# A change to a kernel

A Trainium2 kernel in raw Bass. Each change is traced through the code before it is run; then its result is given, and at the end why.

## The inputs

From the reference program:

~~~python
kernel_name = 'mk_recurrent_d4_jaxref_r8_c3e849'
~~~

The reference program's inputs, by name, type and shape:

~~~text
L0_attn_hidden_states: float32 [16, 256, 128]
L0_attn_alpha: float32 [1, 1, 128]
L0_attn_fc_w: float32 [128, 128]
L0_attn_fc_b: float32 [128]
L0_attn_fc_r_w: float32 [128, 128]
L0_attn_fc_r_b: float32 [128]
L0_attn_fc_i_w: float32 [128, 128]
L0_attn_fc_i_b: float32 [128]
L0_attn_fc_gate_w: float32 [128, 128]
L0_attn_fc_gate_b: float32 [128]
L0_attn_norm_w: float32 [128]
L0_attn_norm2_w: float32 [128]
L0_attn_mlp_gate_w: float32 [384, 128]
L0_attn_mlp_gate_b: float32 [384]
L0_attn_mlp_fc_w: float32 [384, 128]
L0_attn_mlp_fc_b: float32 [384]
L0_attn_out_w: float32 [128, 384]
L0_attn_out_b: float32 [128]
L0_ffn_wqkv: float32 [2, 128, 1536]
L0_ffn_q_scale: float32 [2, 64]
L0_ffn_k_scale: float32 [2, 64]
L0_ffn_wo: float32 [2, 512, 128]
L0_ffn_ln_g: float32 [2, 128]
L0_ffn_ln_b: float32 [2, 128]
L0_ffn_w1: float32 [2, 128, 682]
L0_ffn_b1: float32 [2, 682]
L0_ffn_w2: float32 [2, 341, 128]
L0_ffn_b2: float32 [2, 128]
L1_attn_w_attn: float32 [384, 128]
L1_attn_w_proj: float32 [128, 128]
L1_ffn_Wg: float32 [128, 8]
L1_ffn_bg: float32 [8]
L1_ffn_W1: float32 [8, 128, 512]
L1_ffn_b1: float32 [8, 512]
L1_ffn_W2: float32 [8, 512, 128]
L1_ffn_b2: float32 [8, 128]
L2_attn_Wqa: float32 [128, 64]
L2_attn_Wqb: float32 [64, 128]
L2_attn_Wkva: float32 [128, 32]
L2_attn_Wkvb: float32 [32, 64]
L2_attn_Wout: float32 [128, 128]
L2_attn_bout: float32 [128]
L2_ffn_W1: float32 [512, 128]
L2_ffn_b1: float32 [512]
L2_ffn_W2: float32 [128, 512]
L2_ffn_b2: float32 [128]
L3_attn_W_kv: float32 [128, 32]
L3_attn_g_kv: float32 [32]
L3_attn_W_kdec: float32 [32, 128]
L3_attn_W_vdec: float32 [32, 128]
L3_attn_W_q: float32 [128, 64]
L3_attn_W_qdec: float32 [64, 128]
L3_attn_W_krope: float32 [128, 512]
L3_attn_W_qrope: float32 [64, 512]
L3_attn_W_o: float32 [128, 128]
L3_ffn_w_freq_real: float32 [128, 128]
L3_ffn_w_freq_imag: float32 [128, 128]
L3_ffn_bias: float32 [128]
~~~

## The kernel

This version passes the check below. Parts that the changes do not touch are left out, as marked.

~~~python
from contextlib import ExitStack
import numpy as np
import concourse.bass as bass
from concourse import mybir
ALU = mybir.AluOpType
ACT = mybir.ActivationFunctionType
AX = mybir.AxisListType
F32 = mybir.dt.float32
BF16 = mybir.dt.bfloat16
I32, U32 = mybir.dt.int32, mybir.dt.uint32
P = 128
B, L = 16, 256
N = B * L
TILE = 512
NT = N // TILE
U = 4
H16, D8 = 16, 8
GW = 64
KEY_LAG, VALUE_LAG = 4, 6
ROUND = 3
RING = 4
H8, D64 = 8, 64
HID = 341
HCH = [(0, 128), (128, 128), (256, HID - 256)]
FCH = [(0, 128), (128, 128), (256, 128)]
NEXP, EH = 8, 512
BIG = -1e30
CREDIT = 3
def const_cast():
    i = np.arange(P)
    ident = np.eye(P)
# ... lines 32 to 40 left out
    parts = [("ident", ident), ("causal_q", causal), ("causal_k", causal.T), ("local_q0", local_q0),
# ... lines 42 to 49 left out
def const_local_rope():
    half = np.arange(0, D64, 2, dtype=np.float32)
# ... lines 52 to 54 left out
    base = (half.astype(np.float64) + 0.4 * D64) / (1.4 * D64)
# ... lines 56 to 78 left out
def const_alibi():
# ... lines 80 to 88 left out
    rows = np.stack([hi, mid, lo]).reshape(3, -1)
    ones = np.ones_like(rows)
    return np.concatenate([ones, -rows], 0), np.concatenate([rows, ones], 0)
def widths(parts):
    at, where = 0, {}
    for name, n in parts:
        where[name] = (at, n)
        at += n
    return where, at
CAST = widths([(n, a.shape[1]) for n, a in const_cast()])
CONF = widths([(n, a.shape[1]) for n, a in const_f32()])
DH = [d * 1 + h * D8 for d in range(D8) for h in range(H16)]
W_L0A = widths([("fc", P), ("fr", P), ("fi", P), ("gate", P), ("mg", 3 * P), ("mf", 3 * P), ("mo", 3 * P), ("fc_b", 1),
                ("fr_b", 1), ("fi_b", 1), ("gate_b", 1), ("norm", 1), ("norm2", 1), ("alpha", 1), ("mo_b", 1),
                ("mg_b", 3), ("mf_b", 3)])
W_L0F = widths([("wq", 512), ("wk", 512), ("wv", 512), ("wo", 512), ("w1", 2 * HID),
# ... lines 105 to 112 stand in the diff
W_L3 = widths([("wkv", 32), ("gkv", 1), ("kd", P), ("vd", P), ("qT", P), ("qd", P), ("qr", 512), ("kr", 512), ("wo", P),
               ("cos", 4 * L), ("sin", 4 * L), ("dc", P), ("ds", P), ("dsn", P), ("dcm", P), ("dsm", P), ("fr", P),
               ("fi", P), ("fb", 1)])
def pack(tile, where):
    def part(name, lo=0, n=None, rows=P):
        at, width = where[name]
        n = width - lo if n is None else n
        return tile[0:rows, at + lo:at + lo + n]
    return part
class Core:
    pass
def at_least(eng, sem, value):
    if isinstance(value, int) and value <= 0:
        return
    eng.wait_ge(sem, value)
# ... lines 128 to 131 left out
        for lag, stage in stages:
            if 0 <= i - lag < NT:
                stage(i - lag)
def layer_norm(k, call, src, dst, shift=False, affine=None, gate=None):
    nc, s = k.nc, k.s
    base = call * NT
    cols = lambda t: slice(t * TILE, (t + 1) * TILE)
    with ExitStack() as ctx:
# ... lines 140 to 142 left out
        hs = ctx.enter_context(nc.sbuf_tensor(f"ln_hs{call}", [P, U, TILE], F32)) if shift else None
        block = ctx.enter_context(nc.Block())
        if shift or gate is not None:
            @block.gpsimd
            def _(pool):
                if shift:
                    rows = hs[64:128, :, :].rearrange("p u (b l) -> p (u b) l", l=L)
                    nc.gpsimd.memset(rows[:, :, 0:1], 0.0).then_inc(s.ln_zero, 1)
                    pool.wait_ge(s.ln_zero, k.shifts + 1)
                for t in range(NT):
                    if shift:
                        pool.wait_ge(s.ln_free, base + t + 1)
# ... lines 155 to 160 left out
        def _(pe):
            def centre(t):
                pe.wait_ge(s.ln_free, base + t + 1)
# ... lines 164 to 171 left out
            def variance(t):
                pe.wait_ge(s.ln_squared, base + t + 1)
# ... lines 174 to 177 left out
        def _(act):
# ... lines 179 to 181 left out
            def square(t):
                act.wait_ge(s.ln_centred, base + t + 1)
                nc.scalar.activation(sq[:, t % U, :], k.ps[:, t % U, :], ACT.Square).then_inc(s.ln_squared, 1)
            def rsqrt(t):
                act.wait_ge(s.ln_var, base + t + 1)
                nc.scalar.activation(rs[:, t % U, :], k.ps[:, U + t % U, :], ACT.Abs_reciprocal_sqrt, bias=k.eps5[:, 0:1]
                                     ).then_inc(s.ln_rstd, 1)
            def square_root(t):
                act.wait_ge(s.ln_rstd, base + t + 1)
# ... lines 191 to 193 left out
        def _(dve):
# ... lines 195 to 201 left out
            def shifted(t):
                if shift:
                    dve.wait_ge(s.ln_free, base + t + 1)
# ... lines 205 to 207 left out
            def exact(t):
                u = t % U
                dve.wait_ge(s.ln_rstd2, base + t + 1)
                nc.vector.scalar_tensor_tensor(out=y2[:, u, :], in0=k.ps[:, U + u, :], scalar=1e-5, in1=y2[:, u, :],
                                               op0=ALU.add, op1=ALU.mult).then_inc(s.ln_vy2, 1)
                dve.wait_ge(s.ln_vy2, base + t + 1)
                nc.vector.scalar_tensor_tensor(out=rs[:, u, :], in0=y2[:, u, :], scalar=-3.0, in1=rs[:, u, :],
                                               op0=ALU.add, op1=ALU.mult).then_inc(s.ln_exact, 1)
                dve.wait_ge(s.ln_exact, base + t + 1)
                nc.vector.scalar_tensor_tensor(out=dst[:, cols(t)], in0=rs[:, u, :], scalar=-0.5, in1=k.ps[:, u, :],
                                               op0=ALU.mult, op1=ALU.mult).then_inc(s.ln_free, 1)
                if affine:
                    dve.wait_ge(s.ln_free, base + U + t + 1)
# ... lines 221 to 225 left out
def rms_norm(k, call, src, dst, weight, rows=P, mean="mean", before=None):
    nc, s = k.nc, k.s
    base = call * NT
    cols = lambda t: slice(t * TILE, (t + 1) * TILE)
    with ExitStack() as ctx:
# ... lines 231 to 234 left out
        block = ctx.enter_context(nc.Block())
        x = lambda t: k.ps[0:rows, t % U, :] if before else src[:, cols(t)]
        @block.tensor
        def _(pe):
            def product(t):
                if before:
                    pe.wait_ge(s.rms_free, base + t + 1)
                    nc.tensor.matmul(k.ps[0:rows, t % U, :], before[0], before[1][:, cols(t)], start=True, stop=True
                                     ).then_inc(s.rms_product, 1)
            def square_mean(t):
                pe.wait_ge(s.rms_squared, base + t + 1)
                nc.tensor.matmul(k.ps[0:rows, U + t % U, :], k.cf(mean, rows=rows, n=rows), sq[0:rows, t % U, :],
                                 start=True, stop=True).then_inc(s.rms_mean, 1)
            norm_steps(pe, (0, product), (1, square_mean))
        @block.scalar
        def _(act):
            def square(t):
                act.wait_ge(s.rms_free, base + t + 1)
                if before:
                    act.wait_ge(s.rms_product, t + 1)
                nc.scalar.activation(sq[0:rows, t % U, :], x(t), ACT.Square).then_inc(s.rms_squared, 1)
            def rsqrt(t):
                act.wait_ge(s.rms_mean, base + t + 1)
                nc.scalar.activation(rs[0:rows, t % U, :], k.ps[0:rows, U + t % U, :], ACT.Abs_reciprocal_sqrt,
                                     bias=k.eps6[0:rows, 0:1]).then_inc(s.rms_rstd, 1)
            def square_root(t):
                act.wait_ge(s.rms_rstd, base + t + 1)
                nc.scalar.activation(y2[0:rows, t % U, :], rs[0:rows, t % U, :], ACT.Square).then_inc(s.rms_rstd2, 1)
            norm_steps(act, (0, square), (2, rsqrt), (2, square_root))
        @block.vector
        def _(dve):
            nc.vector.tensor_scalar(wh[0:rows, :], weight, -0.5, None, ALU.mult).then_inc(s.rms_weight, 1)
            dve.wait_ge(s.rms_weight, call + 1)
            def exact(t):
                u = t % U
                dve.wait_ge(s.rms_rstd2, base + t + 1)
                nc.vector.scalar_tensor_tensor(out=y2[0:rows, u, :], in0=k.ps[0:rows, U + u, :], scalar=1e-6,
                                               in1=y2[0:rows, u, :], op0=ALU.add, op1=ALU.mult).then_inc(s.rms_vy2, 1)
# ... lines 273 to 282 left out
    base = call * NT
# ... lines 284 to 287 left out
        block = ctx.enter_context(nc.Block())
# ... lines 289 to 360 left out
def recurrent_mixer(k, w, work):
    nc, s = k.nc, k.s
    XN, S, Y = k.XN, k.S, k.Y
# ... lines 364 to 367 left out
    sp = outer.enter_context(nc.sbuf_tensor("mix_sp", [P, 6], F32))
    with ExitStack() as ctx:
        ig = ctx.enter_context(nc.sbuf_tensor("mix_i", [P, 2, TILE], F32))
        block = ctx.enter_context(nc.Block())
        @block.tensor
        def _(pe):
            with pe.Fori(0, NT // 2) as turn:
                i = turn * 2
                for u in range(2):
                    pe.wait_ge(s.mix_used, i + u + 1)
                    for n, name in enumerate(("fr", "fi", "fc")):
                        nc.tensor.matmul(k.ps[:, 2 * n + u, :], w(name), Hb[:, tok(i + u)], start=True, stop=True
                                         ).then_inc(s.mix_product, 1)
        @block.scalar
        def _(act):
            nc.scalar.activation(sp[:, 0:1], w("alpha"), ACT.Abs).then_inc(s.sp_step, 1)
            act.wait_ge(s.sp_step, 1)
            nc.scalar.activation(sp[:, 1:2], sp[:, 0:1], ACT.Exp, scale=-1.0).then_inc(s.sp_step, 1)
            act.wait_ge(s.sp_step, 2)
            nc.scalar.activation(sp[:, 2:3], sp[:, 1:2], ACT.Ln, bias=k.cf("ones", n=1)).then_inc(s.sp_step, 1)
            with act.Fori(0, NT // 2) as turn:
                i = turn * 2
                for u in range(2):
                    act.wait_ge(s.mix_product, 3 * (i + u) + 2)
                    nc.scalar.activation(R[:, tok(i + u)], k.ps[:, u, :], ACT.Sigmoid, bias=w("fr_b"))
                    nc.scalar.activation(ig[:, u, :], k.ps[:, 2 + u, :], ACT.Sigmoid, bias=w("fi_b")
                                         ).then_inc(s.mix_sigmoid, 1)
# ... lines 395 to 412 left out
        block = ctx.enter_context(nc.Block())
        @block.tensor
        def _(pe):
            for t in range(NT):
                nc.tensor.matmul(k.ps[:, t, :], w("gate"), Hb[:, t * TILE:(t + 1) * TILE], start=True, stop=True
                                 ).then_inc(s.gate_product, 1)
# ... lines 419 to 433 left out
        def _(pool):
            for c in range(NC):
                cols = slice(c * 2 * TILE, (c + 1) * 2 * TILE)
                pool.wait_ge(s.decay, c + 1)
                nc.gpsimd.tensor_tensor(a2[:, c, :], R[:, cols], R[:, cols], ALU.mult).then_inc(s.decay2, 1)
            for t in range(NT):
                cols = slice(t * TILE, (t + 1) * TILE)
                pool.wait_ge(s.gated, t + 1)
                nc.gpsimd.tensor_tensor(Uv[:, cols], Uv[:, cols], XN[:, cols], ALU.add).then_inc(s.hs2, 1)
# ... lines 443 to 475 left out
def live(i, lag):
    return not isinstance(i, int) or 0 <= i - lag < B
# ... lines 478 to 480 left out
LA_VALUE_LAG, LA_RING = 1, 2
LA_SCALED_FIRST = 2
LA_MAX_AT = 6
POOL_SCALED = [(1, 0, 0), (1, 1, 1), (1, 2, 0), (1, 3, 1), (0, 0, 0), (0, 1, 1)]
def local_attention(k, layer, w, rope, X0, Yd):
    nc, s, ps = k.nc, k.s, k.ps
    row0 = layer * B
# ... lines 488 to 490 left out
    with ExitStack() as ctx:
        sb = lambda n, shape, dt=F32: ctx.enter_context(nc.sbuf_tensor(f"la{layer}_{n}", shape, dt))
# ... lines 493 to 508 left out
        pr = sb("pr", [P, LA_RING, 320])
# ... lines 510 to 512 left out
        block = ctx.enter_context(nc.Block())
# ... lines 514 to 562 left out
        def _(pe):
# ... lines 564 to 593 left out
                nc.tensor.matmul(ps[:, 4, 0:128], k.cb("ident"), k.cb("local_q0"), start=False, stop=True)
                nc.tensor.matmul(ps[:, 4, 128:320], q[:, 128:256], kk[:, 64:256], start=True, stop=False)
                nc.tensor.matmul(ps[:, 4, 128:320], k.cb("ident"), k.cb("local_q1"), start=False, stop=True
                                 ).then_inc(s.la_score, 1)
# ... lines 598 to 605 left out
                nc.tensor.matmul(ps[:, 5, 0:192], k.cb("ident"), k.cb("local_k0"), start=False, stop=False)
                nc.tensor.matmul(ps[:, 5, 0:192], sel, mT[:, n, 0:192], start=False, stop=True)
                nc.tensor.matmul(ps[:, 5, 192:320], kk[:, 128:256], q[:, 128:256], start=True, stop=False)
                nc.tensor.matmul(ps[:, 5, 192:320], k.cb("ident"), k.cb("local_k0", 0, P), start=False, stop=False)
# ... lines 610 to 629 left out
                    nc.tensor.matmul(ps[:, 2 + q, :], hs[:, n, q * P:(q + 1) * P], w("wv"), start=True, stop=True
                                     ).then_inc(s.la_vprod, 1)
# ... lines 632 to 645 left out
                    m = nc.tensor.matmul(ps[:, 6, 0:L], w("wo", c * P, P), oT[:, c, :], start=(c == 0), stop=(c == 3))
# ... lines 647 to 654 left out
            def step(i, n):
                for x in range(H8):
                    if live(i, 0) and x in LA_PRODUCTS:
                        product(i, n, LA_PRODUCTS[x])
                    row = 1 if x >= LA_MAX_AT else 2
# ... lines 660 to 665 left out
                    row = 3 if x >= LA_VALUE_LAG else 4
# ... lines 667 to 722 left out
        def _(dve):
# ... lines 724 to 751 left out
            def step(i, n):
                b = row0 + i
                for x in range(H8):
# ... lines 755 to 767 left out
                    row = 1 if x >= LA_MAX_AT else 2
# ... lines 769 to 792 left out
                    if live(i, 1) and x in (2, 3):
                        half = own[:LA_SCALED_FIRST] if x == 2 else own[LA_SCALED_FIRST:]
# ... lines 795 to 804 left out
            rows_pipeline(dve, step, 4, NS)
def attention(k, call, slots, stack_dt, scale, rounds, value_from, value_w, out_w, out_b, make):
    nc, s, ps = k.nc, k.s, k.ps
    row0 = call * B
    rd0 = k.rounds
    sd0 = k.stack_dmas
    with ExitStack() as ctx:
        sb = lambda n, shape, dt=F32: ctx.enter_context(nc.sbuf_tensor(f"at{call}_{n}", shape, dt))
        a = Core()
        a.value_from = value_from
        a.row0, a.rd0, a.slots = row0, rd0, slots
        a.value_row = 1 if slots > 2 else 2
        xv = sb("xv", [a.value_from[0], slots, L])
        a.Qs = sb("qs", [P, slots, H16 * L], stack_dt)
        a.Ks = sb("ks", [P, slots, H16 * L], stack_dt)
        V = sb("v", [P, slots, 2, 2, 8 * GW + GW])
        nm = sb("nm", [P, 2, H16])
        nb = sb("nb", [P, 2, H16], BF16)
        m2 = sb("m2", [P, 2, P])
        mT = sb("mt", [P, slots, L], BF16)
        pr = sb("pr", [P, RING, 384])
        raw = sb("raw", [P, 2 * L])
        sums = sb("sums", [P, L])
        oT = sb("oT", [P, L])
        def heads(n, q, parity, half):
            lo = 4 * GW * parity + GW // 2 * half
# ... lines 831 to 837 left out
        block = ctx.enter_context(nc.Block())
# ... lines 839 to 873 left out
        def _(pool):
            nc.gpsimd.memset(a.Ks[:], 0.0).then_inc(s.at_zeroed, 1)
# ... lines 876 to 882 left out
            m.then_inc(s.at_init, 1)
# ... lines 884 to 889 stand in the diff
                        pool.wait_ge(s.at_rec, b - 3)
                        at_least(pool, s.at_out, b - 4)
                        for g in range(4):
                            r = slice(32 * g, 32 * g + 32)
# ... lines 894 to 904 left out
        def _(pe):
# ... lines 906 to 939 left out
                nc.tensor.matmul(o[:, 0:128], k.cb("ident"), k.cb("causal_q"), start=False, stop=True)
                nc.tensor.matmul(o[:, 128:384], q[:, 128:256], kk[:, 0:256], start=True, stop=False)
                nc.tensor.matmul(o[:, 256:384], k.cb("ident"), k.cb("causal_q"), start=False, stop=True
                                 ).then_inc(s.at_score, 1)
            def keyed(i, n, h):
                u = H16 * (row0 + i) + h
                if h == 0:
                    pe.wait_ge(s.at_mt, row0 + i + 1)
                at_least(pe, s.at_prob, u - 1)
                q, kk = a.Qs[:, n, h * L:(h + 1) * L], a.Ks[:, n, h * L:(h + 1) * L]
# ... lines 950 to 962 stand in the diff
                    pe.wait_ge(s.at_vread, row0 + i + 1)
                g, j = h // 4, h % 4
                lo, row = 4 * GW * (g % 2) + GW * j, GW * (g // 2)
                o = ps[row:row + GW, 7, g % 2 * L:(g % 2 + 1) * L]
                w = pr[:, h % RING, :]
                nc.tensor.matmul(o, V[:, n, 0, g // 2, lo:lo + GW], w[:, 0:L], start=(j == 0), stop=False)
                nc.tensor.matmul(o[:, P:L], V[:, n, 1, g // 2, lo:lo + GW], w[:, L:L + P], start=False, stop=(j == 3)
                                 ).then_inc(s.at_attended, 1)
            def step(i, n):
                for x in range(H16):
                    if live(i, 0) and x % ROUND == 0 and x // ROUND < rounds:
                        product(i, n, x // ROUND)
                    if live(i, 3) and x == 1:
                        shifts(i)
                    if live(i, 2):
                        maxima(i - 2, (n - 2) % slots, x)
                    for stage, lag in ((keyed, KEY_LAG), (values, VALUE_LAG)):
                        row = 3 + (x < lag)
                        if live(i, row):
                            stage(i - row, (n - row) % slots, (x - lag) % H16)
                    if live(i, a.value_row) and x == 7:
# ... lines 984 to 988 left out
        def _(act):
            a.act_init(act)
            def step(i, n):
                b = row0 + i
                for x in range(H16):
                    for half, at, row in ((0, VALUE_LAG + 8, 3), (1, VALUE_LAG, 4)):
                        if live(i, row) and x == at:
                            act.wait_ge(s.at_attended, H16 * (b - row) + 8 * (half + 1))
                            at_least(act, s.at_divided, 4 * (b - row))
                            r = slice(64 * half, 64 * half + 64)
                            nc.scalar.copy(raw[r, :], ps[r, 7, :]).then_inc(s.at_raw, 1)
                    row = 3 + (x < KEY_LAG)
                    if live(i, row):
                        h = (x - KEY_LAG) % H16
                        u = H16 * (b - row) + h
                        act.wait_ge(s.at_keyed, u + 1)
                        at_least(act, s.at_attended, u - RING + 1)
                        nc.scalar.activation(pr[:, h % RING, :], ps[:, 4 + h % 2, 0:384], ACT.Exp, scale=scale
                                             ).then_inc(s.at_prob, 1)
                    if live(i, 0):
                        a.act_round(act, i, n, x)
                    if live(i, 3) and x == 1:
                        act.wait_ge(s.at_shift, b - 2)
                        if live(i, 3 + slots):
                            at_least(act, s.at_keyed, H16 * (b - 2 - slots))
                        nc.scalar.copy(mT[:, (n - 3) % slots, :], ps[:, 1, 0:L]).then_inc(s.at_mt, 1)
                    if live(i, 4) and x == VALUE_LAG + 1:
                        act.wait_ge(s.at_raw, 2 * (b - 3))
                        for g in range(4):
                            r = g // 2 * GW + GW // 2 * (1 - g % 2)
                            m = nc.scalar.copy(sums[32 * g:32 * g + 32, :], raw[r:r + 32, g % 2 * L:(g % 2 + 1) * L])
# ... lines 1020 to 1033 left out
        def _(dve):
            nc.vector.memset(a.Qs[:], 0.0).then_inc(s.at_zeroed, 1)
            def step(i, n):
                b = row0 + i
                for x in range(H16):
                    if live(i, 2):
                        dve.wait_ge(s.at_score, H16 * (b - 2) + x + 1)
                        if x == 0:
                            at_least(dve, s.at_m2, 3 * (b - 2))
                        nc.vector.tensor_reduce(nm[:, 0, x:x + 1], ps[:, 2 + x % 2, 0:128], AX.X, ALU.max, negate=True)
                        nc.vector.tensor_reduce(nm[:, 1, x:x + 1], ps[:, 2 + x % 2, 128:384], AX.X, ALU.max,
                                                negate=True).then_inc(s.at_max, 1)
                    if live(i, 0):
                        a.vector_round(dve, i, n, x)
                    if live(i, 4) and x == VALUE_LAG + 3:
                        dve.wait_ge(s.at_sums, b - 3)
                        nc.vector.reciprocal(sums[:], sums[:]).then_inc(s.at_rec, 1)
                    if live(i, 4) and x == 15:
                        dve.wait_ge(s.at_out, b - 3)
                        to = k.S[:, bass.ds((i - 4) * L, L)]
# ... lines 1054 to 1060 left out
                if live(i, 2):
                    c = 3 * (b - 2)
                    dve.wait_ge(s.at_max, H16 * (b - 1))
# ... lines 1064 to 1066 left out
                    nc.vector.tensor_copy(m2[:, :, 0:H16], nb[:]).then_inc(s.at_m2, 1)
# ... lines 1068 to 1071 left out
def split_stacks(k, a, sb, name):
    nc, s = k.nc, k.s
    a.parts = sb("parts", [P, 3, 2 * L], BF16)
# ... lines 1075 to 1087 left out
    def leading(act, i, src):
        at_least(act, s.at_scratch, 32 * (a.row0 + i))
        nc.scalar.copy(a.parts[:, 0, :], src).then_inc(s.at_hi, 1)
# ... lines 1091 to 1094 left out
    def middle(act, i):
        act.wait_ge(s.at_res, a.row0 + i + 1)
        nc.scalar.copy(a.parts[:, 1, :], a.res[:]).then_inc(s.at_mid, 1)
    def last(pool, i):
        pool.wait_ge(s.at_mid, a.row0 + i + 1)
        nc.gpsimd.tensor_tensor(a.parts[:, 2, :], a.res[:], a.parts[:, 1, :], ALU.subtract).then_inc(s.at_parts, 1)
    a.leading, a.rest, a.middle, a.last = leading, rest, middle, last
def alibi_attention(k, w, alibi):
    nc, s, ps = k.nc, k.s, k.ps
    def make(a, sb):
        split_stacks(k, a, sb, "alibi")
        half = H16 * L // 2
        rows16 = sb("alibi", [P, half], BF16)
        parts = [(j, c, slice(32 * j + 64 * c, 32 * j + 64 * c + 6)) for j in range(2) for c in range(2)]
        a.pool_round = lambda pool, i, n, x: a.last(pool, i) if x == 6 else None
        def load(sp):
            for j, c, r in parts:
                sp.dma_start(k.Y[r, 0:half], alibi[j][:, c * half:(c + 1) * half]).then_inc(s.alibi_loaded, 16)
# ... lines 1113 to 1122 stand in the diff
            nc.scalar.copy(rows16[:], k.Y[:, 0:half]).then_inc(s.alibi_cast, 1)
        a.act_init = cast
        def product(i, n, r):
            nc.tensor.matmul(ps[:, 0, 0:L], w("wq"), k.XN[:, bass.ds(i * L, L)], start=True, stop=True)
            return nc.tensor.matmul(ps[:, 0, L:2 * L], w("wk"), k.XN[:, bass.ds(i * L, L)], start=True, stop=True)
# ... lines 1128 to 1143 left out
    nc, s, ps = k.nc, k.s, k.ps
# ... lines 1145 to 1179 left out
def latent_attention(k, w, fold, kvn):
    nc, s, ps = k.nc, k.s, k.ps
    def make(a, sb):
        ta, tb = sb("ta", [P, 2, 2 * L]), sb("tb", [P, 2, 2 * L])
        qk = sb("parts", [P, 2, 5, L])
# ... lines 1185 to 1230 left out
        def pool_round(pool, i, n, x):
            p = x // ROUND
            if x % ROUND == 2 and 1 <= p < 5:
# ... lines 1234 to 1236 left out
                    at_least(pool, s.at_scratch, 32 * (a.row0 + i))
                nc.gpsimd.tensor_tensor(qk[:, (p - 1) // 2, 1 + c:4 + c:2, :], ta[:, e, :].rearrange("p (a t) -> p a t", a=2),
# ... lines 1239 to 1245 stand in the diff
    XN = k.XN
    tokens = k.Y
    sorted_in = nc.dram_tensor("experts_in", (XT * P, P), F32).ap()
    sorted_out = nc.dram_tensor("experts_out", (XT * P, P), F32).ap()
    by_tile = lambda dram, lo, hi: dram[lo * P:hi * P, :].rearrange("(t p) d -> p t d", p=P)
    with ExitStack() as ctx:
# ... lines 1252 to 1257 stand in the diff
        gs = sb("gs", [P, NCH, NEXP])
        best = sb("best", [P, NCH])
        pick = sb("pick", [P, NCH])
        at = sb("at", [P, NCH, NEXP])
# ... lines 1262 to 1280 left out
        hr = sb("hr", [P, 2, EH])
        hT = sb("ht", [P, 2, EH])
# ... lines 1283 to 1291 stand in the diff
                nc.gpsimd.iota(count_i[:], [[1, XT]], base=0, channel_multiplier=0).then_inc(s.moe_iota, 1)
                for e in range(NEXP):
# ... lines 1294 to 1305 left out
                pool.wait_ge(s.moe_scattered, 16 * NCH)
# ... lines 1307 to 1313 stand in the diff
                    m = nc.tensor.transpose(ps[:, 0, c * NEXP:(c + 1) * NEXP], scores[:, c * P:(c + 1) * P],
                                            k.cf("identf", n=NEXP, rows=NEXP))
# ... lines 1316 to 1327 left out
                nc.tensor.matmul(ps[:, 0, n:2 * n], k.cf("before"), flat, start=True, stop=True
                                 ).then_inc(s.moe_prefix, 1)
            @block.scalar
            def _(act):
# ... lines 1332 to 1338 stand in the diff
            @block.vector
            def _(dve):
                n = NCH * NEXP
# ... lines 1342 to 1404 left out
            def _(sp):
                for j in range(2):
                    sp.dma_start(xs[:, cuts[j]:cuts[j + 1], :], by_tile(sorted_in, cuts[j], cuts[j + 1])
                                 ).then_inc(s.moe_sorted, 16)
                    sp.wait_ge(s.moe_sorted, 16 * (j + 1))
                for lo, hi in ((0, XT - 6), (XT - 6, XT)):
                    sp.wait_ge(s.moe_stored, hi)
                    sp.dma_start(by_tile(sorted_out, lo, hi), ys[:, lo:hi, :]).then_inc(s.moe_kept, 16)
                sp.wait_ge(s.moe_kept, 32)
            @block.gpsimd
            def _(pool):
                def step(i, n):
                    if has(i, 0):
                        if isinstance(i, int):
                            pool.wait_ge(s.moe_sorted, 16 if i < first else 32)
                        at_least(pool, s.moe_turned, i - 1)
                        nc.gpsimd.tensor_copy(xin[:, n, :], xs[:, bass.ds(i, 1), :].rearrange("p t d -> p (t d)")
                                              ).then_inc(s.moe_fetched, 1)
                    if isinstance(i, int) and i == first - 1:
                        pool.wait_ge(s.moe_sorted, 32)
                tile_pipeline(pool, step)
# ... lines 1426 to 1434 left out
                        nc.tensor.matmul(ps[:, 2 + m, :], xT[:, m, :], w("w1")[:, bass.ds(e1 * EH, EH)], start=True, stop=True
                                         ).then_inc(s.moe_hidden, 1)
# ... lines 1437 to 1462 left out
            def _(act):
                def step(i, n):
                    if has(i, 2):
                        t = i - 2
                        act.wait_ge(s.moe_turn, t + 1)
                        at_least(act, s.moe_out, t - 1)
                        nc.scalar.activation(hT[:, n, :], ps[:, 4 + n, :], ACT.Relu).then_inc(s.moe_relu, 1)
                    if has(i, 0):
                        act.wait_ge(s.moe_turned, i + 1)
                        at_least(act, s.moe_hidden, i - 1)
                        nc.scalar.copy(xT[:, n, :], ps[:, n, 0:P]).then_inc(s.moe_features, 1)
                tile_pipeline(act, step)
# ... lines 1475 to 1495 left out
            def _(pool):
                for c in range(NCH):
                    g = c // GR
                    gathered = (s.moe_gathered0, s.moe_gathered1)[g % 2]
                    if c % GR == 0:
                        at_least(pool, gathered, 16 * GR * (g // 2))
                    nc.gpsimd.indirect_dma_start(xs[:, c, :], None, sorted_out,
                                                 bass.IndirectOffsetOnAxis(place_i[:, c:c + 1], 0)).then_inc(gathered, 16)
            @block.tensor
            def _(pe):
                for t in range(NT):
                    g = 4 * t // GR
                    pe.wait_ge((s.moe_gathered0, s.moe_gathered1)[g % 2], 16 * GR * (g // 2 + 1))
                    for q in range(4):
                        m = nc.tensor.transpose(ps[:, t, q * P:(q + 1) * P], xs[:, 4 * t + q, :], k.cf("identf"))
                    m.then_inc(s.moe_back, 1)
            @block.scalar
            def _(act):
                for t in range(NT):
                    act.wait_ge(s.moe_back, NT + t + 1)
                    nc.scalar.copy(k.Y[:, t * TILE:(t + 1) * TILE], ps[:, t, :])
def ternary(k, call, wt):
    nc, s, ps = k.nc, k.s, k.ps
    n = 512
    with ExitStack() as ctx:
# ... lines 1521 to 1523 left out
        hi = ctx.enter_context(nc.sbuf_tensor(f"tern_hi{call}", [P, n], F32))
        block = ctx.enter_context(nc.Block())
        @block.vector
        def _(dve):
            base = 8 * call
# ... lines 1529 to 1544 left out
        def _(pe):
            pe.wait_ge(s.tern, 8 * call + 1)
            nc.tensor.matmul(ps[:, 0, 0:1], k.cf("mean"), part[:, 0:1], start=True, stop=True).then_inc(s.tern_mean, 1)
def fold_products(k, sem, jobs):
    nc, ps = k.nc, k.ps
# ... lines 1550 to 1553 left out
        def _(pe):
            for j, (out, pairs) in enumerate(jobs):
                m, n = out.shape[0], out.shape[-1]
                for e, (a, b) in enumerate(pairs):
                    mm = nc.tensor.matmul(ps[0:m, j, 0:n], a, b, start=(e == 0), stop=(e == len(pairs) - 1))
                mm.then_inc(k.s.fold, 1)
        @block.vector
        def _(dve):
            for j, (out, pairs) in enumerate(jobs):
                m, n = out.shape[0], out.shape[-1]
                dve.wait_ge(k.s.fold, done + j + 1)
                nc.vector.tensor_copy(out, ps[0:m, j, 0:n]).then_inc(k.s.folded, 1)
def gated_linear(k, call, weight, bias, src, out):
    nc, s, ps = k.nc, k.s, k.ps
    base = call * NT
    cols = lambda t: slice(t * TILE, (t + 1) * TILE)
    with nc.Block() as block:
        @block.tensor
        def _(pe):
            for t in range(NT):
                nc.tensor.matmul(ps[:, t, :], weight, src[:, cols(t)], start=True, stop=True).then_inc(s.lin_product, 1)
        @block.scalar
        def _(act):
            for t in range(NT):
                act.wait_ge(s.lin_product, t + 1)
                nc.scalar.activation(k.Y[:, cols(t)], ps[:, t, :], ACT.Silu, bias=bias).then_inc(s.silu, 1)
        @block.vector
        def _(dve):
            for t in range(NT):
                dve.wait_ge(s.silu, base + t + 1)
                nc.vector.tensor_tensor(k.Y[:, cols(t)], k.S[:, cols(t)], k.Y[:, cols(t)], ALU.mult).then_inc(s.gate_times, 1)
                dve.wait_ge(s.gate_times, base + t + 1)
                nc.vector.tensor_tensor(k.X[:, cols(t)], k.X[:, cols(t)], k.Y[:, cols(t)], ALU.add).then_inc(s.gate_added, 1)
        @block.sync
        def _(sp):
            for t in range(NT):
                sp.wait_ge(s.gate_added, base + t + 1)
                sp.dma_start(out[:, cols(t)], k.X[:, cols(t)]).then_inc(s.out_stored, 16)
            sp.wait_ge(s.out_stored, 16 * NT)
class Signals:
    def __init__(self, new):
# ... lines 1595 to 1599 left out
        self.load_moe = new("load_moe")
# ... lines 1601 to 1690 left out
        self.at_score = new("at_score")
        self.at_m2 = new("at_m2")
# ... lines 1693 to 1698 stand in the diff
        self.at_raw = new("at_raw")
        self.at_zeroed = new("at_zeroed")
# ... lines 1701 to 1710 left out
        self.alibi_rows = new("alibi_rows")
# ... lines 1712 to 1715 left out
        self.moe_scored = new("moe_scored")
# ... lines 1717 to 1748 left out
def program(nc, x, cast, conf, rope0, alibi_q, alibi_k, l0a, l0f0, l0f1, l1, moe, moeb, l2, l3, out, stop=99):
    with ExitStack() as ctx:
# ... lines 1751 to 1753 left out
        sb = lambda n, shape, dt=F32: ctx.enter_context(nc.sbuf_tensor(n, shape, dt))
        k.X, k.XN, k.S, k.Y = (sb(n, [P, N]) for n in ("x", "xn", "s", "y"))
# ... lines 1756 to 1758 left out
        k.cb, k.cf = pack(castt, CAST[0]), pack(conft, CONF[0])
        k.ps = ctx.enter_context(nc.psum_tensor("ps", [P, 8, TILE], F32))
# ... lines 1761 to 1765 left out
                def _(sp):
                    sp.dma_start(out, buf[:]).then_inc(s.out_stored, 16)
                    sp.wait_ge(s.out_stored, 16)
        stack = ExitStack()
        with stack:
            new = lambda n, shape, dt=F32: stack.enter_context(nc.sbuf_tensor(n, shape, dt))
            f0, f1, r0 = new("w_l0f0", [P, W_L0F[1]]), new("w_l0f1", [P, W_L0F[1]]), new("w_l0t", [P, W_L0T[1]])
            with nc.sbuf_tensor("w_l0a", [P, W_L0A[1]], F32) as a0:
                with nc.Block() as block:
                    @block.sync
                    def _(sp):
                        sp.dma_start(conft[:], conf).then_inc(s.load_const, 16)
                        for t in range(4):
                            cols = slice(t * N // 4, (t + 1) * N // 4)
                            sp.dma_start(k.X[:, cols], x[:, cols]).then_inc(s.load_x, 16)
                        sp.dma_start(raw, cast).then_inc(s.load_const, 16)
                        sp.dma_start(a0[:], l0a).then_inc(s.load_l0a, 16)
                        sp.dma_start(r0[:], rope0).then_inc(s.load_l0f, 16)
                        sp.dma_start(f0[:], l0f0).then_inc(s.load_l0f, 16)
                        sp.dma_start(f1[:], l0f1).then_inc(s.load_l0f, 16)
                        sp.wait_ge(s.load_x, 64)
                    @block.vector
                    def _(dve):
                        nc.vector.memset(k.eps5[:], 1e-5).then_inc(s.credit, 1)
                        nc.vector.memset(k.eps6[:], 1e-6).then_inc(s.credit, 1)
                        nc.vector.sem_inc(s.ln_free, U)
                        nc.vector.sem_inc(s.rms_free, U)
                        nc.vector.sem_inc(s.ff_gelu, CREDIT)
                        nc.vector.sem_inc(s.ff_value_used, CREDIT)
                        nc.vector.sem_inc(s.ff_hid_used, CREDIT)
                        nc.vector.sem_inc(s.ff_out_used, 2)
                        nc.vector.sem_inc(s.mix_used, 2)
                        dve.wait_ge(s.load_const, 32)
                        nc.vector.tensor_copy(castt[:], raw).then_inc(s.cast, 1)
# ... lines 1800 to 1805 left out
                    def _(sp):
                        sp.wait_ge(s.load_l0a, 16)
# ... lines 1808 to 1815 left out
                def _(sp):
                    sp.wait_ge(s.load_l0f, 48)
            hid = k.XN
            for layer, t in enumerate((f0, f1)):
# ... lines 1820 to 1825 left out
                feed_forward(k, 1 + layer, NT * 3 * (1 + layer), hid, HCH,
                             lambda lo, n: w("w1", HID + lo, n), lambda c, n: w("b1g", c, 1, rows=n),
                             lambda lo, n: w("w1", lo, n), lambda c, n: w("b1a", c, 1, rows=n),
                             lambda c, n: w("w2", c * P, P, rows=n), w("b2"), k.Y, k.Y)
                if stop == 4 + 2 * layer:
# ... lines 1831 to 1852 stand in the diff
            t2 = inner.enter_context(nc.sbuf_tensor("w_l2", [P, W_L2[1]], F32))
            fold = inner.enter_context(nc.sbuf_tensor("l2_fold", [P, 5, P], F32))
            w2 = pack(t2, W_L2[0])
            with nc.Block() as block:
                @block.sync
                def _(sp):
                    sp.dma_start(t2[:], l2).then_inc(s.load_l2, 16)
                    sp.wait_ge(s.load_l2, 16)
# ... lines 1861 to 1880 left out
                def _(sp):
                    sp.dma_start(t3[:], l3).then_inc(s.load_l3, 16)
                    sp.wait_ge(s.load_l3, 16)
# ... lines 1884 to 1897 left out
def lay(where, **parts):
    packed = np.zeros((P, where[1]), np.float32)
    for name, a in parts.items():
        at, n = where[0][name]
        a = np.asarray(a)
        a = a.reshape(a.shape[0], -1)
        assert a.shape[1] == n, (name, a.shape, n)
        packed[:a.shape[0], at:at + n] = a
    return packed
def chunked(a, rows=P):
# ... lines 1908 to 1910 left out
def padded(a, sizes):
    out, at = [], 0
# ... lines 1913 to 1916 left out
def kernel(**inputs):
# ... lines 1918 to 1921 left out
    packs = {}
# ... lines 1923 to 1928 left out
    col = lambda x: x.reshape(-1, 1)
# ... lines 1930 to 1938 left out
    for l in range(2):
        wq, wk, wv = np.split(a["wqkv"][l], 3, 1)
        b1 = a["b1"][l].reshape(-1, 1)
        packs[f"l0f{l}"] = lay(W_L0F, wq=wq[:, halves], wk=wk[:, halves], wv=wv, wo=chunked(a["wo"][l]),
                               w1=a["w1"][l], w2=padded(a["w2"][l], sizes), q1=four(a["q_scale"][l][:32]),
                               q2=four(a["q_scale"][l][32:]), k1=four(a["k_scale"][l][:32]), k2=four(a["k_scale"][l][32:]),
                               lg=col(a["ln_g"][l]), lb=col(a["ln_b"][l]), b1a=padded(b1[:HID], sizes),
# ... lines 1946 to 1954 stand in the diff
    a, f = g("L2_attn_"), g("L2_ffn_")
# ... lines 1956 to 1975 left out
~~~

## The check

Each version is built for the chip and then run in the instruction-level simulator with its race detector on. The run must end, and the outputs must be finite and agree with the reference within bounds. A version can fail by a data race, a semaphore race, a deadlock, NaN or inf, wrong values, a read of memory that it has not written, or a refusal by the build. The simulator fills memory that was never written with NaN and refuses most reads of bytes that still belong to an earlier tile.

## Change 1, to the kernel above

~~~diff
--- before.py
+++ after.py
@@ -105,8 +105,8 @@
                 ("w2", 3 * P), ("q1", 1), ("q2", 1), ("k1", 1), ("k2", 1), ("lg", 1), ("lb", 1), ("b1a", 3),
                 ("b1g", 3), ("b2", 1)])
 W_L0T = widths([("qc", L), ("qs", L), ("kc", L), ("ks", L)])
-W_L1 = widths([("wq", P), ("wk", P), ("wv", P), ("wo", P)])
-W_MOE = widths([("wg", NEXP), ("bg", 1), ("w1", NEXP * EH), ("w2", NEXP * EH)])
+W_L1 = widths([("wq", P), ("wk", P), ("wv", P), ("wo", P), ("wg", NEXP), ("bg", 1)])
+W_MOE = widths([("w1", NEXP * EH), ("w2", NEXP * EH)])
 W_MOEB = widths([("b1", NEXP * EH), ("b2", NEXP * P)])
 W_L2 = widths([("qaT", P), ("qb", P), ("qbr", P), ("kvaT", P), ("kb", P), ("kbr", P), ("vb", P), ("wo", P), ("bo", 1),
                ("cos", L), ("sin", L), ("f1", 512), ("f1b", 4), ("f2", 512), ("f2b", 1)])
@@ -884,6 +884,14 @@
             def step(i, n):
                 b = row0 + i
                 for x in range(H16):
+                    row = 3 + (x < KEY_LAG)
+                    if live(i, row):
+                        h = (x - KEY_LAG) % H16
+                        u = H16 * (b - row) + h
+                        pool.wait_ge(s.at_prob, u + 1)
+                        diagonal = pr[:, h % RING, :].rearrange("p (c t) -> p c t", c=3)[:, 0:3:2, :]
+                        nc.gpsimd.affine_select(out=diagonal, in_=diagonal, pattern=[[0, 2], [1, P]], compare_op=ALU.is_ge,
+                                                fill=0.0, base=0, channel_multiplier=-1).then_inc(s.at_masked, 1)
                     if live(i, 0):
                         a.pool_round(pool, i, n, x)
                     if live(i, 4) and x == VALUE_LAG + 4:
@@ -950,13 +958,11 @@
                 o = ps[:, 4 + h % 2, :]
                 sel = k.cb("sel", h * P, P)
                 nc.tensor.matmul(o[:, 0:256], kk[:, 0:128], q[:, 0:256], start=True, stop=False)
-                nc.tensor.matmul(o[:, 0:128], k.cb("ident"), k.cb("causal_k"), start=False, stop=False)
                 nc.tensor.matmul(o[:, 0:256], sel, mT[:, n, 0:256], start=False, stop=True)
                 nc.tensor.matmul(o[:, 256:384], kk[:, 128:256], q[:, 128:256], start=True, stop=False)
-                nc.tensor.matmul(o[:, 256:384], k.cb("ident"), k.cb("causal_k"), start=False, stop=False)
                 nc.tensor.matmul(o[:, 256:384], sel, mT[:, n, 128:256], start=False, stop=True).then_inc(s.at_keyed, 1)
             def values(i, n, h):
-                pe.wait_ge(s.at_prob, H16 * (row0 + i) + h + 1)
+                pe.wait_ge(s.at_masked, H16 * (row0 + i) + h + 1)
                 if h % 8 == 0:
                     at_least(pe, s.at_raw, 2 * (row0 + i) - 1 + h // 8)
                 if h == 0:
@@ -1113,10 +1119,10 @@
         a.load_constant_rows = load
         def fill(sp):
             sp.wait_ge(s.alibi_cast, 1)
-            for n in range(a.slots):
-                for j, c, r in parts:
-                    sp.dma_start((a.Qs, a.Ks)[j][48:54, n, c * half:(c + 1) * half], rows16[r, :]).then_inc(s.alibi_rows, 16)
-            sp.wait_ge(s.alibi_rows, 64 * a.slots)
+            for j, c, r in parts:
+                sp.dma_start((a.Qs, a.Ks)[j][48:54, :, c * half:(c + 1) * half],
+                             rows16[r, :].unsqueeze(1).to_broadcast([6, a.slots, half])).then_inc(s.alibi_rows, 16)
+            sp.wait_ge(s.alibi_rows, 64)
         a.fill_constant_rows = fill
         def cast(act):
             act.wait_ge(s.alibi_loaded, 64)
@@ -1239,7 +1245,7 @@
                                         tb[:, e, :].rearrange("p (a t) -> p a t", a=2), ALU.add).then_inc(s.at_sum, 1)
         a.pool_round = pool_round
     attention(k, 2, 2, F32, float(40.0 ** -0.5), 5, (32, kvn), w("vd", rows=32), w("wo"), None, make)
-def experts(k, w, both):
+def experts(k, wgate, weights, both):
     nc, s, ps = k.nc, k.s, k.ps
     NCH = N // P
     XT = NCH + NEXP - 1
@@ -1252,6 +1258,8 @@
         sb = lambda n, shape, dt=F32: ctx.enter_context(nc.sbuf_tensor(f"moe_{n}", shape, dt))
         bias = sb("bias", [P, W_MOEB[1]])
         wb = pack(bias, W_MOEB[0])
+        both_w = sb("weights", [P, W_MOE[1]])
+        w = pack(both_w, W_MOE[0])
         xs = sb("xs", [P, XT, P])
         ys = sb("ys", [P, XT, P])
         scores = sb("scores", [NEXP, N])
@@ -1283,9 +1291,10 @@
         with nc.Block() as block:
             @block.sync
             def _(sp):
-                sp.dma_start(bias[:], both).then_inc(s.load_moe, 16)
                 sp.wait_ge(s.moe_init, 2)
                 sp.dma_start(by_tile(sorted_in, 0, XT), ys[:]).then_inc(s.moe_cleared, 16)
+                sp.dma_start(both_w[:], weights).then_inc(s.load_moe, 16)
+                sp.dma_start(bias[:], both).then_inc(s.load_moe, 16)
                 sp.wait_ge(s.load_moe, 32)
             @block.gpsimd
             def _(pool):
@@ -1307,7 +1316,7 @@
             @block.tensor
             def _(pe):
                 for t in range(NT):
-                    nc.tensor.matmul(ps[0:NEXP, t, :], w("wg"), XN[:, t * TILE:(t + 1) * TILE], start=True, stop=True
+                    nc.tensor.matmul(ps[0:NEXP, t, :], wgate("wg"), XN[:, t * TILE:(t + 1) * TILE], start=True, stop=True
                                      ).then_inc(s.moe_gate, 1)
                 pe.wait_ge(s.moe_scored, NT)
                 for c in range(NCH):
@@ -1332,7 +1341,7 @@
                 for t in range(NT):
                     act.wait_ge(s.moe_gate, t + 1)
                     nc.scalar.activation(scores[:, t * TILE:(t + 1) * TILE], ps[0:NEXP, t, :], ACT.Identity,
-                                         bias=w("bg", rows=NEXP)).then_inc(s.moe_scored, 1)
+                                         bias=wgate("bg", rows=NEXP)).then_inc(s.moe_scored, 1)
                 for t in range(NT):
                     act.wait_ge(s.moe_back, t + 1)
                     nc.scalar.copy(tokens[:, t * TILE:(t + 1) * TILE], ps[:, 1 + t % 7, :]).then_inc(s.moe_tokens, 1)
@@ -1693,6 +1702,7 @@
         self.at_shift = new("at_shift")
         self.at_mt = new("at_mt")
         self.at_prob = new("at_prob")
+        self.at_masked = new("at_masked")
         self.at_divided = new("at_divided")
         self.at_attended = new("at_attended")
         self.at_sums = new("at_sums")
@@ -1831,22 +1841,16 @@
                     return dump(k.Y)
         with ExitStack() as inner:
             t1 = inner.enter_context(nc.sbuf_tensor("w_l1", [P, W_L1[1]], F32))
-            tm = inner.enter_context(nc.sbuf_tensor("w_moe", [P, W_MOE[1]], F32))
             with nc.Block() as block:
                 @block.sync
                 def _(sp):
                     sp.dma_start(t1[:], l1).then_inc(s.load_l1, 16)
-                    sp.dma_start(tm[:], moe).then_inc(s.load_moe, 16)
                     sp.wait_ge(s.load_l1, 16)
             layer_norm(k, 3, k.X, k.XN, gate=0)
             alibi_attention(k, pack(t1, W_L1[0]), (alibi_q, alibi_k))
             if stop == 8:
                 return dump(k.S)
-            with nc.Block() as block:
-                @block.sync
-                def _(sp):
-                    sp.wait_ge(s.load_moe, 16)
-            experts(k, pack(tm, W_MOE[0]), moeb)
+            experts(k, pack(t1, W_L1[0]), moe, moeb)
             if stop == 9:
                 return dump(k.Y)
         with ExitStack() as inner:
@@ -1946,9 +1950,10 @@
                                b1g=padded(b1[HID:], sizes), b2=col(a["b2"][l]))
     a = g("L1_attn_")
     wq, wk, wv = np.split(a["w_attn"], 3, 0)
-    packs["l1"] = lay(W_L1, wq=wq.T[:, DH], wk=wk.T[:, DH], wv=wv.T, wo=a["w_proj"].T)
-    a = g("L1_ffn_")
-    packs["moe"] = lay(W_MOE, wg=a["Wg"], bg=col(a["bg"]), w1=a["W1"].transpose(1, 0, 2),
+    f = g("L1_ffn_")
+    packs["l1"] = lay(W_L1, wq=wq.T[:, DH], wk=wk.T[:, DH], wv=wv.T, wo=a["w_proj"].T, wg=f["Wg"], bg=col(f["bg"]))
+    a = f
+    packs["moe"] = lay(W_MOE, w1=a["W1"].transpose(1, 0, 2),
                        w2=chunked(a["W2"].reshape(-1, P)))
     on_all = lambda x: np.broadcast_to(x.reshape(1, -1), (P, x.size))
     packs["moeb"] = lay(W_MOEB, b1=on_all(a["b1"]), b2=on_all(a["b2"]))
~~~

### Trace

1. The diff, hunk by hunk.
- `W_L1` gains `wg` and `bg`, and `W_MOE` loses them.
- In `attention`, the pool masks `pr[:, h % RING, :]` in place and increments `at_masked`.
- `keyed` drops its two `causal_k` matmuls (PSUM banks 4 and 5), and `values` waits on `at_masked`.
- `fill` issues 4 broadcast DMAs into Qs and Ks rows 48:54, in place of 4 per slot. The final wait becomes 64.
- `experts` takes `wgate`, allocates `both_w` itself, and loads it and `bias` on `load_moe`.
- The gate matmul and its bias use `wgate`.
- `at_masked` is created.
- `program` drops `tm` and its wait, and `kernel` repacks.

2. Is the mask's geometry right? `keyed` writes keys 0..127 against queries 0..255 in columns 0:256, and keys 128..255 against queries 128..255 in 256:384. The view with c=3 and slice `0:3:2` takes columns 0:128 and 256:384. Both are diagonal blocks with the key on the partition and the query on t. The condition is t - p >= 0, which keeps key <= query. The pattern `[[0, 2], [1, P]]` gives counts 2 and 128, matching the view. Columns 128:256 are wholly legal keys and stay untouched. The geometry is right.

3. Is the operand legal? `pr` is an SBUF F32 tensor. GpSimd cannot reach PSUM, and none is touched here. The partition dimension is dim 0, and later dims step 256 and 1 elements inside the row. In the mask, which starts at partition 0, each Q7 core works on its own 16 partitions of `pr` and reads nothing there that another core wrote, so the warning about consecutive Pool instructions has no object for its read.

4. Ordering on `pr`, run by hand with row0=0.
- u=0: ACT writes slot 0 and `at_prob` becomes 1. The pool waits for 1, masks, and `at_masked` becomes 1. PE `values` waits for `H16 * (row0 + i) + h + 1` = 1.
- u=4: slot 0 again. ACT waits for `at_attended` >= 1, which follows the values matmul of u=0, which follows mask 0. The write is therefore ordered after both the mask and the read.
- u=255: the pool waits for `at_prob` 256 and `values` for `at_masked` 256. Call 1 starts at row0=16, so its first wait is 257 and the counts continue.
The columns that the pool leaves alone are ordered for PE through `at_prob` and then `at_masked`. No race appears.

5. Does a cycle form? At position x the pool masks h=x-4, the same x at which ACT makes it, and PE consumes it at x+2. ACT's exp precedes `act_round` at the same x and needs `keyed` of that x, which needs `at_prob` >= u-1, two heads earlier. For x=10 the pool also waits for `at_rec` b-3. That needs the raw copies of batch i-4, whose last head is masked at x=3 and attended at x=5, so both are earlier. The pool's `last` at x=6 follows the mask for h=2, which ACT reaches on its own positions. The ring of 4 covers the lag of 2: exp of u needs attended u-3 in count, that is head u-4, which PE issues at position x-2. Parts of the round functions are left out; the printed waits all point backwards in x or stay at the same x, where they run one way, from PE to ACT to the pool and from PE to DVE.

6. Does `keyed` remain a sound PSUM group? For columns 0:256, start=True, then `sel` with stop=True over the same columns. For 256:384, start=True clears the bank's bits, but the first group is already closed, so its data stays. The Trainium skill's PSUM page says only bits are cleared. Both groups still accumulate correctly.

7. Can exp now overflow on the unmasked upper triangle? The maxima come from causally masked scores, so a future key may exceed the maximum. For latent attention only ordinary score differences remain. For ALiBi the rows are `[ones, -rows]` and `[rows, ones]`, which gives slope times (key minus query), positive for a future key and up to 127 times the slope. With the usual 16-head first slope of 0.707 that is about 89.8, against the fp32 exp limit of about 88.7. An inf in `pr` is then possible for a few corner elements. `affine_select` replaces rather than multiplies, so inf becomes fill 0.0 and never reaches a matmul. The slope lines are left out, as is whether an intermediate inf alone stops the run. This stays an open risk of E, not a certain fault.

8. `fill`. The destination is [6, slots, half], and the source is [6, half] unsqueezed and broadcast to [6, slots, half], so shapes agree. The destination names each element once, and the DMA page allows a source to repeat. Four DMAs times 16 gives 64, which equals the new wait. Any other waiter on `alibi_rows` would be in unseen lines; none is printed. Both sides carry the same data as the per-slot form, provided the stacks are bf16 as before.

9. `experts` weights. `load_moe` gets 16 from weights and 16 from bias, and SP waits for 32, the full total. Partial increments from two DMAs cannot mislead a wait for the sum. The expert matmuls reading `w("w1")` are printed in a later block, after this wait. In the first block PE and ACT read `wgate`, held in `t1`, loaded before `layer_norm` and alive through `inner`. The removed wait for 16 guarded only `tm`, which no longer exists.

10. Space. `w_moe` shrinks by 9 floats and `w_l1` grows by 9. Both are live in `experts` before and after, so that peak does not grow. ALiBi attention gets about 32 KiB freer.

11. Packing. `wg=f["Wg"]` and `bg=col(f["bg"])` use the same arrays as before. `a = f` precedes the W1, W2, b1 and b2 uses. `W_MOE` names match the `lay` keyword names, and `wgate("bg", rows=NEXP)` reads 8 filled rows.

12. Weighing. No race, count error or lifetime fault was found. The riskiest new access is the pool's in-place write of `pr`, closed by `pe.wait_ge(s.at_masked, ...)` together with ACT's `at_least(act, s.at_attended, u - RING + 1)`. What remains is a transient inf in the ALiBi exp, overwritten before use, which would matter only if intermediates are checked. The forecast is a pass, with E as the main alternative.

Verdict before the run: it passes the check (chance of passing: 66 in 100).

### Result

The version produced NaN or inf.

~~~text
NonfiniteError: dt.float32@ps_set+2048:[[4096, 128], [1, 384]]_acted has 74 nonfinite elements, 0.15055338541666669%
~~~

## Why change 1 failed

Another version passed the same check. Against the failing version (the hunks that bear on the fault; 9 others are left out):

~~~diff
--- before.py
+++ after.py
@@ -884,17 +884,9 @@
             def step(i, n):
                 b = row0 + i
                 for x in range(H16):
-                    row = 3 + (x < KEY_LAG)
-                    if live(i, row):
-                        h = (x - KEY_LAG) % H16
-                        u = H16 * (b - row) + h
-                        pool.wait_ge(s.at_prob, u + 1)
-                        diagonal = pr[:, h % RING, :].rearrange("p (c t) -> p c t", c=3)[:, 0:3:2, :]
-                        nc.gpsimd.affine_select(out=diagonal, in_=diagonal, pattern=[[0, 2], [1, P]], compare_op=ALU.is_ge,
-                                                fill=0.0, base=0, channel_multiplier=-1).then_inc(s.at_masked, 1)
                     if live(i, 0):
                         a.pool_round(pool, i, n, x)
-                    if live(i, 4) and x == VALUE_LAG + 4:
+                    if live(i, 4) and x == value_lag + 4:
                         pool.wait_ge(s.at_rec, b - 3)
                         at_least(pool, s.at_out, b - 4)
                         for g in range(4):
@@ -958,11 +950,13 @@
                 o = ps[:, 4 + h % 2, :]
                 sel = k.cb("sel", h * P, P)
                 nc.tensor.matmul(o[:, 0:256], kk[:, 0:128], q[:, 0:256], start=True, stop=False)
+                nc.tensor.matmul(o[:, 0:128], k.cb("ident"), k.cb("causal_k"), start=False, stop=False)
                 nc.tensor.matmul(o[:, 0:256], sel, mT[:, n, 0:256], start=False, stop=True)
                 nc.tensor.matmul(o[:, 256:384], kk[:, 128:256], q[:, 128:256], start=True, stop=False)
+                nc.tensor.matmul(o[:, 256:384], k.cb("ident"), k.cb("causal_k"), start=False, stop=False)
                 nc.tensor.matmul(o[:, 256:384], sel, mT[:, n, 128:256], start=False, stop=True).then_inc(s.at_keyed, 1)
             def values(i, n, h):
-                pe.wait_ge(s.at_masked, H16 * (row0 + i) + h + 1)
+                pe.wait_ge(s.at_prob, H16 * (row0 + i) + h + 1)
                 if h % 8 == 0:
                     at_least(pe, s.at_raw, 2 * (row0 + i) - 1 + h // 8)
                 if h == 0:
~~~

The message reports nonfinite values from an activation in `ps` at element offset 2048, which is bank 4 at 512 per bank. Its 384 columns match `nc.scalar.activation(pr[:, h % RING, :], ps[:, 4 + h % 2, 0:384], ACT.Exp, scale=scale`, so the head is even. 74 of 128 × 384 = 49152 elements is the printed 0.1505%.

The change removed both `k.cb("causal_k")` matmuls from `keyed`, so future keys reach Exp without a mask. `maxima` still masks with `causal_q`, so the subtracted maximum does not bound them. Above about 88.7 an fp32 exponential is inf. ALiBi likely supplies this: its `ones, -rows` and `rows, ones` terms grow towards future keys. The message does not name the call, and the slopes are not printed. `affine_select` comes only after Exp, too late for a checker that inspects the activation's result.

The repair restores the two matmuls, returns `values` to `at_prob` and drops the pool masking. Masked scores are again hugely negative before Exp, which cures the overflow itself.

Harm on a chip is unclear (not run). By the code, `fill=0.0` replaces the bad elements before `values` reads `pr`, and columns 128:256 are legal. The deciding rule, that an intermediate inf in an activation's result fails, comes from the message.

The trace in hindsight. Step 7 found the mechanism, and steps 7 and 12 then discounted it. Step 7 asked "whether an intermediate inf alone stops the run" and left it open. The check lists "NaN or inf" as a failure apart from "wrong values" and does not limit it to the outputs, so a later overwrite should not have been counted as protection; the message settles that it gives none.

Its arithmetic was also thin. With the assumed slope 0.707, the bias alone passes 88.7 only at distances 126 and 127, which is 3 elements per diagonal block and 6 over both. The query-key score difference was not added. 74 elements is roughly what distances from 120 up would give (36 per block, 72 in all), so a modest score difference widens the corner considerably. Latent attention was dismissed with "only ordinary score differences remain", which no printed bound supports.

The printed `keyed` without `causal_k`, beside maxima that keep `causal_q`, shows the maximum no longer bounds the exponent. The ordering and counting steps, 4, 5, 8 and 9, recount correctly.

To carry over. When a causal mask moves from before Exp to after it, bound the masked-out scores against the subtracted maximum, position bias included. Under a check that inspects an activation's result, an inf in that result still fails even if it is overwritten later.
